# A change to a kernel

A Trainium2 kernel in raw Bass. Each change is traced through the code before it is run; then its result is given, and at the end why.

## The inputs

From the reference program:

~~~python
kernel_name = 'mk_seq_postln_d2_jaxref_r8_ab6b9d'
~~~

The reference program's inputs, by name, type and shape:

~~~text
L0_attn_x: float32 [32, 256, 128]
L0_attn_Wq: float32 [128, 128]
L0_attn_bq: float32 [128]
L0_attn_Wk: float32 [128, 128]
L0_attn_bk: float32 [128]
L0_attn_Wv: float32 [128, 128]
L0_attn_bv: float32 [128]
L0_attn_Wo: float32 [128, 128]
L0_attn_bo: float32 [128]
L0_attn_rel_emb: float32 [255, 8]
L0_ffn_w_gate: float32 [128, 8]
L0_ffn_b_gate: float32 [8]
L0_ffn_W1: float32 [8, 128, 512]
L0_ffn_b1: float32 [8, 512]
L0_ffn_W2: float32 [8, 512, 128]
L0_ffn_b2: float32 [8, 128]
L1_attn_W_in: float32 [512, 128]
L1_attn_conv_w: float32 [256, 4]
L1_attn_conv_b: float32 [256]
L1_attn_W_x: float32 [96, 256]
L1_attn_W_dt: float32 [256, 64]
L1_attn_b_dt: float32 [256]
L1_attn_A_log: float32 [256, 16]
L1_attn_Dp: float32 [256]
L1_attn_W_out: float32 [128, 256]
L1_ffn_w_gate: float32 [352, 128]
L1_ffn_w_up: float32 [352, 128]
L1_ffn_w_down: float32 [128, 352]
~~~

## The kernel

This version passes the check below. Parts that the changes do not touch are left out, as marked.

~~~python
import concourse.bass as bass
from concourse import mybir
from contextlib import ExitStack
FP32 = mybir.dt.float32
BF16 = mybir.dt.bfloat16
I32 = mybir.dt.int32
U32 = mybir.dt.uint32
ALU = mybir.AluOpType
ACT = mybir.ActivationFunctionType
AX = mybir.AxisListType.X
P = 128
D = 128
B, L = 32, 256
N = B * L
NT = N // P
TPB = L // P
EPS = 1e-5
def make_identity(nc, ident, ready):
    nc.gpsimd.memset(ident[:], 1.0).then_inc(ready, 1)
    nc.gpsimd.wait_ge(ready, 1)
    nc.gpsimd.affine_select(out=ident[:], in_=ident[:], compare_op=ALU.is_equal, fill=0.0, base=0,
                            pattern=[[-1, P]], channel_multiplier=1).then_inc(ready, 1)
def starts(b):
    return isinstance(b, int) and b == 0
H, DH = 16, 8
HH = H // 2
G = 16
STEPS = L // G
# ... lines 29 to 31 left out
RELW = L + STEPS - 1
def relative_row(delta):
    r = delta + MAX_SEQ - 1
# ... lines 35 to 37 left out
def attention(nc, x, wq, bq, wk, bk, wv, bv, wo, bo, rel_tab, x1_all):
    sem = nc.alloc_semaphore
    with ExitStack() as memory:
        sb = lambda name, shape, dt=FP32: memory.enter_context(nc.sbuf_tensor(name, shape, dt))
        ps = lambda name, shape: memory.enter_context(nc.psum_tensor(name, shape, FP32))
# ... lines 43 to 51 left out
        ident = sb("ident_a", [P, P])
# ... lines 53 to 56 left out
        xT = sb("xT", [P, L])
        qT = sb("qT", [P, L])
        kT = sb("kT", [P, 2, L])
        v_exp = sb("v_exp", [P, 2, TPB, 4, 160])
        q_rel = sb("q_rel", [P, 2, H, L])
        q_blk = sb("q_blk", [P, 2, H, L])
        clipped = sb("clipped", [P, 2, 2, L])
        neg_s = sb("neg_s", [P, 2, 2, L])
        neg_max = sb("neg_max", [P, 2, 2])
        probs = sb("probs", [P, 2, 2, L])
        probsT = sb("probsT", [P, 2, TPB, H, L])
# ... lines 68 to 70 left out
        norm_sb = sb("norm_sb", [P, L])
        ctxT = sb("ctxT", [P, L])
# ... lines 73 to 78 left out
        ps_qk = ps("ps_qk", [P, 2, 2, L])
        ps_rel = ps("ps_rel", [P, 2, 2, L])
        ps_T = ps("ps_T", [P, 2, TPB, 2, P])
        ps_m = ps("ps_m", [P, 2, L])
        ps_c = ps("ps_c", [P, 2, L])
        q_dram = nc.dram_tensor("q_dram", [2, P, L], FP32).ap()
# ... lines 85 to 106 left out
        def lagged(b, par, a, lag):
            return (b, par, a - lag) if a >= lag else (b - 1, 1 - par, a - lag + STEPS)
        with nc.Block() as block:
            @block.sync
            def _(sp):
# ... lines 112 to 116 left out
                def load_x(b, par):
                    sp.dma_start(x_st[:, par], x[bass.ds(b * L, L), :].rearrange("(t p) d -> p t d", p=P)).then_inc(x_in, 16)
# ... lines 119 to 128 left out
                def body(b, par, first, last):
                    if first:
# ... lines 131 to 138 left out
                    if not last:
                        if not first:
# ... lines 141 to 147 left out
                batches(sp, lambda b, par, first, last: body(b, par, first, last))
            @block.gpsimd
            def _(pool):
                make_identity(nc, ident, ident_ok)
# ... lines 152 to 156 left out
                hs = head_sel[:].rearrange("p (h d) -> p h d", d=DH)
                nc.gpsimd.affine_select(out=hs, in_=hs, compare_op=ALU.is_ge, fill=0.0, base=0,
                                        pattern=[[-G, HH], [0, DH]], channel_multiplier=1).then_inc(consts, 1)
                pool.wait_ge(consts, 4)
                nc.gpsimd.affine_select(out=hs, in_=hs, compare_op=ALU.is_ge, fill=0.0, base=G - 1,
# ... lines 162 to 167 left out
                def finish(b, par):
# ... lines 169 to 171 left out
                    for hh in range(2):
                        last = nc.gpsimd.tensor_tensor(
                            r_msk[:, hh], r_inv[:, 3, :, hh].unsqueeze(1).to_broadcast([P, G, STEPS]),
                            group_mask[:].unsqueeze(2).to_broadcast([P, G, STEPS]), ALU.mult)
                    last.then_inc(rmsk_ok, 1)
                    pool.wait_ge(var_ok, b + 1)
                    nc.gpsimd.tensor_tensor(rstd[:, 0], mv[:, :, 1], cst[:, 0, :], ALU.add).then_inc(pool_chain, 1)
                    pool.wait_ge(pool_chain, b + 1)
                    nc.gpsimd.tensor_tensor(rstd[:, 1], rstd[:, 0], cst[:, 1, :], ALU.pow).then_inc(rstd_ok, 1)
                def body(b, par, first, last):
                    if not first:
# ... lines 183 to 187 left out
            def _(act):
                act.wait_ge(weights_in, 16 * (N_WEIGHTS - 1))
                def turned_x(b):
# ... lines 191 to 193 left out
                    nc.scalar.copy(xT[:], ps_m[:, 0, :]).then_inc(xt_sb, 1)
# ... lines 195 to 209 left out
                def evac(b, par, a):
                    act.wait_ge(t_done, b * STEPS + a + 1)
                    out = probsT[:, par].rearrange("p t h (g s) -> p (t h) g s", s=STEPS)[:, :, :, a]
                    nc.scalar.copy(out, ps_T[:, a % 2].rearrange("p t k (h g) -> p (t k h) g", g=G)).then_inc(evac_done, 1)
                def norm(b):
                    act.wait_ge(norm_ps, b + 1)
                    nc.scalar.copy(norm_sb[:], ps_c[:, 1, :]).then_inc(norm_ok, 1)
                def body(b, par, first, last):
                    if first:
                        turned_x(0)
                        query(0)
                    for a in range(STEPS):
                        if a >= 1 or not first:
                            exp(*lagged(b, par, a, 1))
                        if a >= 2 or not first:
                            evac(*lagged(b, par, a, 2))
# ... lines 226 to 229 left out
                        if a == 6 and not first:
# ... lines 231 to 238 left out
            def _(dve):
# ... lines 240 to 242 left out
                def key(b, par):
                    dve.wait_ge(q_sb, b + 1)
                    nc.vector.tensor_scalar(kT[:, par], ps_m[:, 1, :], bk_col[:, 0:1], KSCALE, ALU.add, ALU.mult).then_inc(k_sb, 1)
                def value(b, par):
# ... lines 247 to 249 left out
                    for t in range(TPB):
                        last = nc.vector.tensor_tensor(
                            v_exp[:, par, t].rearrange("p q (r c) -> p (q r) c", c=40)[:, :, 0:DH],
                            ps_m[:, 0, t * D:(t + 1) * D].rearrange("p (h d) -> p h d", d=DH),
                            bv_rep[:].rearrange("p (h d) -> p h d", d=DH), ALU.add)
# ... lines 255 to 266 left out
                def add(b, par, a):
                    for hh in range(2):
                        last = nc.vector.tensor_tensor_reduce(
                            out=neg_s[:, a % 2, hh], in0=clipped[:, a % 2, hh], in1=ps_rel[:, a % 2, hh], scale=-1.0,
                            scalar=3.0e38, op0=ALU.add, op1=ALU.min, accum_out=neg_max[:, a % 2, hh:hh + 1])
                    last.then_inc(add_done, 1)
                def inverse(b, par):
# ... lines 274 to 279 left out
                    nc.vector.tensor_tensor(r_inv[:, 1], r_inv[:, 0], rs, ALU.mult).then_inc(post_chain, 1)
# ... lines 281 to 285 left out
                    nc.vector.tensor_tensor(r_inv[:, 3], r_inv[:, 0], r_inv[:, 2], ALU.mult).then_inc(rinv_ok, 1)
                def context(b, par):
                    dve.wait_ge(norm_ok, b + 1)
                    dve.wait_ge(ctx_ps, b + 1)
                    nc.vector.tensor_tensor(ctxT[:], ps_c[:, 0, :], norm_sb[:], ALU.mult).then_inc(ctx_ok, 1)
                def statistics(b):
# ... lines 292 to 294 left out
                    nc.vector.tensor_tensor(res[:], ps_c[:, 1, :].rearrange("p (t d) -> p t d", d=D),
                                            x1_all[:, bass.ds(b * TPB, TPB), :], ALU.add).then_inc(post_chain, 1)
# ... lines 297 to 305 left out
                def normalize(b):
                    dve.wait_ge(rstd_ok, b + 1)
                    for t in range(TPB):
                        last = nc.vector.tensor_scalar(x1_all[:, bass.ds(b * TPB + t, 1), :], res[:, t:t + 1], mv[:, t, 0:1],
                                                       rstd[:, 1, t:t + 1], ALU.subtract, ALU.mult)
                    last.then_inc(x1_ok, 1)
                def body(b, par, first, last):
                    if first:
                        key(0, 0)
                        value(0, 0)
                    for a in range(STEPS):
                        clip(b, par, a)
                        if a >= 1 or not first:
                            add(*lagged(b, par, a, 1))
                        if not first:
# ... lines 321 to 332 left out
                    if last:
# ... lines 334 to 336 left out
                        add(b, par, STEPS - 1)
# ... lines 338 to 343 left out
            def _(pe):
# ... lines 345 to 348 left out
                def project(b, par, part):
                    if part == 0:
# ... lines 351 to 353 left out
                        for t in range(TPB):
                            last = nc.tensor.transpose(ps_m[:, 0, t * P:(t + 1) * P], x_st[:, par, t], ident[:])
# ... lines 356 to 366 left out
                def scores(b, par, a):
# ... lines 368 to 380 left out
                    for hh in range(2):
                        last = nc.tensor.matmul(ps_rel[:, a % 2, hh], cols(q_rel, hh), rel_sb[:, STEPS - 1 - a:STEPS - 1 - a + L],
                                                start=True, stop=True)
                    last.then_inc(rel_done, 1)
                def turn(b, par, a):
# ... lines 386 to 389 left out
                    for t in range(TPB):
                        for hh in range(2):
                            last = nc.tensor.transpose(ps_T[:, a % 2, t, hh], probs[:, a % 2, hh, t * P:(t + 1) * P], ident[:])
# ... lines 393 to 418 left out
                def body(b, par, first, last):
                    if first:
                        for part in range(3):
                            project(0, 0, part)
                    for a in range(STEPS):
                        scores(b, par, a)
                        if a >= 2 or not first:
                            turn(*lagged(b, par, a, 2))
                        if not last and a in (2, 4, 8):
                            project(b + 1, 1 - par, (2, 4, 8).index(a))
                        if not first:
# ... lines 430 to 442 left out
E, M = 8, 512
# ... lines 444 to 448 left out
def experts(nc, x1_all, w_gate, b_gate, packed_w, x2_dram):
    with ExitStack() as memory:
        sb = lambda name, shape, dt=FP32: memory.enter_context(nc.sbuf_tensor(name, shape, dt))
        ps = lambda name, shape: memory.enter_context(nc.psum_tensor(name, shape, FP32))
# ... lines 453 to 455 left out
        ident = sb("ident_e", [P, P])
        before = sb("before", [P, P])
# ... lines 458 to 476 left out
        total = sb("total", [P, E])
# ... lines 478 to 504 left out
        ps_y = ps("ps_y", [P, 2, 4 * P])
# ... lines 506 to 535 left out
        with nc.Block() as block:
# ... lines 537 to 576 left out
            def _(pool):
                make_identity(nc, ident, ident_ok)
# ... lines 579 to 604 left out
                def inverse_deviation(q):
                    c = slice(q * n, (q + 1) * n)
                    pool.wait_ge(e_var_ok, q + 1)
                    nc.gpsimd.tensor_tensor(rstd[:, 0, c], mv[:, c, 1], cst[:, 0, c], ALU.add).then_inc(e_pool, 1)
# ... lines 609 to 616 left out
            def _(act):
                def turn4(i, par):
# ... lines 619 to 621 left out
                    nc.scalar.copy(xT4[:, par], ps_t[:, par]).then_inc(turned_sb, 1)
# ... lines 623 to 625 left out
                def turned_rows(i, par):
# ... lines 627 to 629 left out
                    nc.scalar.copy(rowsT[:, par], ps_t[:, par, 0:P]).then_inc(rowsT_sb, 1)
# ... lines 631 to 640 left out
            def _(dve):
# ... lines 642 to 647 left out
                def group(i, par):
                    dve.wait_ge(logit_ps, i + 1)
                    nc.vector.tensor_tensor(logits[:, bass.ds(i * 4, 4), :], ps_l[:, par, 0:4 * E].rearrange("p (t e) -> p t e", e=E),
                                            bg_rep[:].unsqueeze(1).to_broadcast([P, 4, E]), ALU.add).then_inc(logit_sb, 1)
# ... lines 652 to 661 left out
                per_e = lambda t: t[:].unsqueeze(2).to_broadcast([P, NT, E])
# ... lines 663 to 667 left out
                nc.vector.tensor_tensor(marked[:], marked[:], rank_w[:].unsqueeze(1).to_broadcast([P, NT, E]), ALU.mult).then_inc(route, 1)
# ... lines 669 to 674 left out
                nc.vector.tensor_tensor_scan(flat(cum), flat(keep), flat(onehot), 0.0, ALU.mult, ALU.add).then_inc(route, 1)
# ... lines 676 to 678 left out
                nc.vector.tensor_scalar(total[:], ps_l[:, 1, 0:E], float(P - 1), None, ALU.add).then_inc(route, 1)
                dve.wait_ge(route, 7)
                nc.vector.tensor_copy(padded_i[:], total[:]).then_inc(route, 1)
# ... lines 682 to 686 left out
                nc.vector.tensor_tensor_scan(ends[:], ones[:, 0:E], padded[:], 0.0, ALU.mult, ALU.add).then_inc(route, 1)
# ... lines 688 to 690 left out
                nc.vector.scalar_tensor_tensor(base[:], base[:], -1.0, ps_l[:, 0, 0:E], ALU.add, ALU.add).then_inc(route, 1)
                dve.wait_ge(route, 13)
                nc.vector.tensor_tensor(cum[:], cum[:], base[:].unsqueeze(2).to_broadcast([P, E, NT]), ALU.add).then_inc(route, 1)
                dve.wait_ge(route, 14)
                nc.vector.tensor_tensor(cum[:], cum[:], onehot[:], ALU.mult).then_inc(route, 1)
                dve.wait_ge(route, 15)
                nc.vector.tensor_reduce(slot_f[:], cum[:].rearrange("p e t -> p t e"), AX, ALU.add).then_inc(route, 1)
                dve.wait_ge(route, 16)
                nc.vector.tensor_copy(slot_i[:], slot_f[:]).then_inc(slots_ok, 1)
                nc.vector.tensor_tensor(past[:], tile_row[:].unsqueeze(2).to_broadcast([1, SLOT_TILES + 1, E]),
                                        ends[0:1].unsqueeze(1).to_broadcast([1, SLOT_TILES + 1, E]), ALU.is_ge).then_inc(e_tile, 1)
                dve.wait_ge(e_tile, 1)
                nc.vector.tensor_reduce(tile_e_f[:], past[:], AX, ALU.add).then_inc(e_tile, 1)
# ... lines 704 to 706 left out
                nc.vector.tensor_reduce(denom[:], expd[:], AX, ALU.add).then_inc(e_tile, 1)
# ... lines 708 to 717 left out
                def tile(i, par, g, gp, j):
# ... lines 719 to 723 left out
                    nc.vector.tensor_tensor(y_st[:, gp, j], ps_y[:, par, 0:D], b2_st[par], ALU.add).then_inc(y_ok, 1)
# ... lines 725 to 727 left out
                for q in range(4):
                    c = slice(q * n, (q + 1) * n)
                    dve.wait_ge(gathered[q], 16 * n)
                    nc.vector.tensor_tensor(y_all[:, c], y_all[:, c], route_p[:, c].unsqueeze(2).to_broadcast([P, n, D]),
                                            ALU.mult).then_inc(summed, 1)
                    dve.wait_ge(summed, 2 * q + 1)
                    nc.vector.tensor_tensor(x1_all[:, c], x1_all[:, c], y_all[:, c], ALU.add).then_inc(summed, 1)
# ... lines 735 to 743 left out
                    for t in range(q * n, (q + 1) * n):
                        last = nc.vector.tensor_scalar(x1_all[:, t], x1_all[:, t], mv[:, t, 0:1], rstd[:, 1, t:t + 1],
                                                       ALU.subtract, ALU.mult)
                    last.then_inc(norm_ok, 1)
            @block.tensor
            def _(pe):
# ... lines 750 to 752 left out
                def turn4(i, par):
# ... lines 754 to 756 left out
                    for t in range(4):
                        last = nc.tensor.transpose(ps_t[:, par, t * P:(t + 1) * P], x_stage[:, par, t], ident[:])
# ... lines 759 to 780 left out
                def turn(i, par, g, gp, j):
# ... lines 782 to 785 left out
                    nc.tensor.transpose(ps_t[:, par, 0:P], rows[:, gp, j], ident[:]).then_inc(rowsT_ps, 1)
                def up(i, par):
                    pe.wait_ge(rowsT_sb, i + 1)
                    pe.wait_ge(w_ok, i + 1)
                    if not early(i):
                        pe.wait_ge(hid_ok, i - 1)
                    for c in range(MC):
                        last = nc.tensor.matmul(ps_h[:, par, c], w1_st[par][:, c], rowsT[:, par], start=True, stop=True)
                    last.then_inc(hid_ps, 1)
                def down(i, par):
                    pe.wait_ge(hid_ok, i + 1)
                    if not early(i):
                        pe.wait_ge(y_ok, i - 1)
                    for c in range(MC):
                        last = nc.tensor.matmul(ps_y[:, par, 0:D], hidden[:, par, c], w2_st[par][:, c],
                                                start=(c == 0), stop=(c == MC - 1))
                    last.then_inc(y_ps, 1)
                def tile(i, par, g, gp, j):
                    turn(i, par, g, gp, j)
                    if not starts(i):
                        down(i - 1, 1 - par)
                    up(i, par)
                sorted_tiles(pe, tile)
                down(SLOT_TILES - 1, 1)
DI, DS, DR, KC = 256, 16, 64, 4
CH = DI // P
BC = 2 * DS
SQ = 2
# ... lines 814 to 819 stand in the diff
        sb = lambda name, shape, dt=FP32: memory.enter_context(nc.sbuf_tensor(name, shape, dt))
        ps = lambda name, shape: memory.enter_context(nc.psum_tensor(name, shape, FP32))
        sem = nc.alloc_semaphore
        ident = sb("ident_s", [P, P])
        w_in_sb = sb("w_in_sb", [P, 2 * DI])
        conv_sb = sb("conv_sb", [P, KC, DI])
        w_conv = sb("w_conv", [P, KC, DI])
        conv_b_sb = sb("conv_b_sb", [P, CH])
        w_x_sb = sb("w_x_sb", [P, CH, DR + BC])
        w_bc3 = sb("w_bc3", [P, CH, 3, BC])
        w_dt_sb = sb("w_dt_sb", [DR + 1, DI])
        a_sb = sb("a_sb", [P, 3, CH, DS])
        d_sb = sb("d_sb", [P, CH])
        w_out_sb = sb("w_out_sb", [P, CH, D])
        pick = sb("pick", [3 * BC, BC, P], BF16)
        x_st = sb("x_st_s", [P, 2, RT, D])
        xT = sb("xT_s", [P, SQ, PAD + L])
        ex = sb("ex", [P, CH, TR])
        den = sb("den", [P, CH, TR])
        xc = sb("xc", [P, 2, CH, TR])
        sz = sb("sz", [P, 2, CH, TR])
        dpre = sb("dpre", [DR + 1, TR])
        bc_f = sb("bc_f", [3 * BC, TR])
        bc_m = sb("bc_m", [3 * BC, TR], BF16)
        bc_r = sb("bc_r", [3 * BC, TR])
        bc_lo = sb("bc_lo", [3 * BC, TR], BF16)
# ... lines 846 to 856 stand in the diff
        stats = sb("stats_s", [P, RT, 6])
        spare = sb("spare_s", [P, 1])
        mv = sb("mv_s", [P, RT, 2])
        rstd = sb("rstd_s", [P, 2, RT])
        cst = sb("cst_s", [P, 2, RT])
        ps_b = ps("ps_b", [P, 2, TR])
        ps_cc = ps("ps_cc", [P, 2, TR])
        ps_y = ps("ps_ys", [P, CH, TR])
        ps_p = ps("ps_p", [P, CH, TR])
        names = ("s_weights_in", "s_ident_ok", "s_consts", "w_ready", "a_ready",
                 "s_x_in", "s_xt_ps", "s_xt_sb", "conv_ps", "xc_ok", "z_ps", "sz_ok",
                 "bc_ps", "bc_act", "dpre_ok", "bc_pool", "bc3_ok", "dt_ps", "soft_ok", "delta_ok", "soft_dve",
                 "b_ps", "c_ps", "decay_ok", "c_ok", "bx_ok", "scan_ok", "prod_ok", "y_ps_n",
                 "yv_ok", "gated_ok", "out_ps", "s_chain", "s_act", "s_var_ok", "s_pool", "s_rstd_ok", "x3_ok")
        (weights_in, ident_ok, consts, w_ready, a_ready,
         x_in, xt_ps, xt_sb, conv_ps, xc_ok, z_ps, sz_ok,
         bc_ps, bc_act, dpre_ok, bc_pool, bc3_ok, dt_ps, soft_ok, delta_ok, soft_dve,
         b_ps, c_ps, decay_ok, c_ok, bx_ok, scan_ok, prod_ok, y_ps_n,
         yv_ok, gated_ok, out_ps, chain_s, act_s, var_ok, pool_s, rstd_ok, x3_ok) = (sem(n) for n in names)
        WEIGHTS = 8
        def rounds(engine, body):
            body(0, 0, True, False)
            body(1, 1, False, False)
            with engine.Fori(2, ROUNDS - 3, 2) as r:
# ... lines 881 to 884 left out
        def lagged(r, par, n, lag):
            return (r, par, n - lag) if n >= lag else (r - 1, 1 - par, n - lag + DS)
        AT_X, AT_CONV, AT_Z, AT_OUT, AT_BC, AT_DT = 0, 1, 5, 7, 9, 11
        with nc.Block() as block:
            @block.sync
            def _(sp):
# ... lines 891 to 898 left out
                def load(r, par):
                    sp.dma_start(x_st[:, par], x2_dram[bass.ds(r * TR, TR), :].rearrange("(t p) d -> p t d", p=P)).then_inc(x_in, 16)
                def body(r, par, first, last):
                    if first:
                        load(0, 0)
                    if not last:
                        sp.wait_ge(x_in, 16 * (r + 1))
                        if not first:
                            sp.wait_ge(xt_ps, r)
                        sp.wait_ge(weights_in, 16 * WEIGHTS)
                        load(r + 1, 1 - par)
                rounds(sp, body)
            @block.gpsimd
            def _(pool):
                make_identity(nc, ident, ident_ok)
                nc.gpsimd.memset(pick[:], 0.0).then_inc(consts, 1)
                nc.gpsimd.memset(cst[:, 0, :], EPS).then_inc(consts, 1)
                nc.gpsimd.memset(cst[:, 1, :], -0.5).then_inc(consts, 1)
                for k in range(3):
                    pool.wait_ge(consts, 3 + k)
                    nc.gpsimd.affine_select(out=pick[:], in_=pick[:], compare_op=ALU.not_equal, fill=1.0, base=-BC * k,
                                            pattern=[[-1, BC], [0, P]], channel_multiplier=1).then_inc(consts, 1)
                def split(r, par):
                    pool.wait_ge(bc_act, 2 * (r + 1))
                    nc.gpsimd.tensor_tensor(bc_m[:], bc_f[:], bc3[:, par], ALU.subtract).then_inc(bc_pool, 1)
                    nc.gpsimd.tensor_tensor(bc_r[:], bc_f[:], bc3[:, par], ALU.subtract).then_inc(bc_pool, 1)
                    pool.wait_ge(bc_pool, 3 * r + 2)
                    nc.gpsimd.tensor_tensor(bc_lo[:], bc_r[:], bc_m[:], ALU.subtract).then_inc(bc_pool, 1)
                def product(r, par, n):
# ... lines 928 to 937 stand in the diff
                        pool.wait_ge(out_ps, r)
                    nc.gpsimd.tensor_tensor(gated[:], yv[:], sz[:, par], ALU.mult).then_inc(gated_ok, 1)
                def inverse_deviation(r):
                    pool.wait_ge(var_ok, r + 1)
                    nc.gpsimd.tensor_tensor(rstd[:, 0], mv[:, :, 1], cst[:, 0], ALU.add).then_inc(pool_s, 1)
                    pool.wait_ge(pool_s, r + 1)
                    nc.gpsimd.tensor_tensor(rstd[:, 1], rstd[:, 0], cst[:, 1], ALU.pow).then_inc(rstd_ok, 1)
                def body(r, par, first, last):
                    if first:
# ... lines 947 to 953 stand in the diff
                        if n == AT_BC + 1 and not last:
                            split(r + 1, 1 - par)
                    if last:
                        gate(r, par)
                        inverse_deviation(r)
                rounds(pool, body)
            @block.scalar
            def _(act):
                act.wait_ge(weights_in, 16 * WEIGHTS)
                nc.scalar.activation(a_sb[:, 1], a_sb[:, 0], ACT.Exp).then_inc(a_ready, 1)
                act.wait_ge(a_ready, 2)
                act.wait_ge(w_ready, 4)
                def turned(r):
                    act.wait_ge(xt_ps, r + 1)
                    if not starts(r):
                        act.wait_ge(z_ps, r)
                    nc.scalar.copy(xT[:, :, PAD:], ps_p[:, 0].rearrange("p (s t) -> p s t", t=L)).then_inc(xt_sb, 1)
                def activated(r, par):
                    act.wait_ge(conv_ps, r + 1)
                    for h in range(CH):
                        last = nc.scalar.activation(xc[:, par, h], ps_p[:, h], ACT.Silu, bias=conv_b_sb[:, h:h + 1])
                    last.then_inc(xc_ok, 1)
                def z_activated(r, par):
                    act.wait_ge(z_ps, r + 1)
                    if not starts(r) and not (isinstance(r, int) and r == 1):
                        act.wait_ge(gated_ok, r - 1)
                    nc.scalar.activation(sz[:, par], ps_p[:], ACT.Silu).then_inc(sz_ok, 1)
                def small(r, par):
                    act.wait_ge(bc_ps, r + 1)
                    if not starts(r):
                        act.wait_ge(bc3_ok, r)
                        act.wait_ge(b_ps, (r - 1) * DS)
                        act.wait_ge(dt_ps, r)
                    nc.scalar.copy(bc_f[:], ps_p[0:3 * BC, 0]).then_inc(bc_act, 1)
                    nc.scalar.copy(bc3[:, par], ps_p[0:3 * BC, 0]).then_inc(bc_act, 1)
                    nc.scalar.copy(dpre[0:DR], ps_p[0:DR, 1]).then_inc(dpre_ok, 1)
                def softplus(r):
                    act.wait_ge(dt_ps, r + 1)
                    if not starts(r):
                        act.wait_ge(delta_ok, r)
                    nc.scalar.activation(ex[:], ps_p[:], ACT.Abs).then_inc(act_s, 1)
                    act.wait_ge(act_s, r * 2 + 1)
                    nc.scalar.activation(den[:], ex[:], ACT.Exp, scale=-1.0).then_inc(act_s, 1)
                    act.wait_ge(act_s, r * 2 + 2)
                    nc.scalar.activation(ex[:], den[:], ACT.Ln, bias=1.0).then_inc(soft_ok, 1)
                def decays(r, par, n):
# ... lines 1000 to 1015 stand in the diff
                    if n == AT_CONV + KC - 1:
                        activated(r, par)
                    if n == AT_Z:
                        z_activated(r, par)
                    if n == AT_BC:
                        small(r, par)
                    if n == AT_DT:
                        softplus(r)
                def body(r, par, first, last):
                    if first:
                        for n in range(DS):
                            prepare(0, 0, n)
                    for n in range(DS):
                        decays(r, par, n)
                        if not last:
                            prepare(r + 1, 1 - par, n)
                rounds(act, body)
            @block.vector
            def _(dve):
                for t in (xT[:, :, 0:PAD], dpre[DR:DR + 1], decay[:, :, :, :, 0:1]):
                    nc.vector.memset(t, 1.0 if t is not None and t.shape[0] == 1 else 0.0).then_inc(w_ready, 1)
                dve.wait_ge(weights_in, 16 * WEIGHTS)
                nc.vector.tensor_tensor(w_conv[:], w_in_sb[:, 0:DI].unsqueeze(1).to_broadcast([P, KC, DI]), conv_sb[:], ALU.mult)
                nc.vector.tensor_copy(w_bc3[:], w_x_sb[:, :, DR:].unsqueeze(2).to_broadcast([P, CH, 3, BC])).then_inc(w_ready, 1)
                dve.wait_ge(a_ready, 1)
                nc.vector.tensor_scalar_mul(a_sb[:, 2], a_sb[:, 1], -1.0).then_inc(a_ready, 1)
                dve.wait_ge(w_ready, 4)
                def parts(r, par):
                    dve.wait_ge(bc_pool, 3 * (r + 1))
                    nc.vector.tensor_copy(bc3[BC:2 * BC, par], bc_m[BC:2 * BC])
                    nc.vector.tensor_copy(bc3[2 * BC:3 * BC, par], bc_lo[2 * BC:3 * BC]).then_inc(bc3_ok, 1)
                def deltas(r, par):
                    dve.wait_ge(soft_ok, r + 1)
# ... lines 1049 to 1067 stand in the diff
                        dve.wait_ge(gated_ok, r)
                    for h in range(CH):
                        last = nc.vector.scalar_tensor_tensor(yv[:, h], xc[:, par, h], d_sb[:, h:h + 1], ps_y[:, h], ALU.mult, ALU.add)
                    last.then_inc(yv_ok, 1)
                def statistics(r):
                    dve.wait_ge(out_ps, r + 1)
                    nc.vector.tensor_tensor(res[:], ps_p[:, 0].rearrange("p (t d) -> p t d", d=D),
                                            x_all[:, bass.ds(r * RT, RT), :], ALU.add).then_inc(chain_s, 1)
                    dve.wait_ge(chain_s, 2 * r + 1)
                    for t in range(RT):
                        last = nc.vector.bn_stats(stats[:, t], res[:, t])
                    last.then_inc(chain_s, 1)
                    dve.wait_ge(chain_s, 2 * r + 2)
                    nc.vector.memset(spare[:], 0.0)
                    for t in range(RT):
                        last = nc.vector.bn_aggr(mv[:, t], stats[:, t])
                    last.then_inc(var_ok, 1)
                def normalize(r):
                    dve.wait_ge(rstd_ok, r + 1)
                    for t in range(RT):
                        last = nc.vector.tensor_scalar(x_all[:, bass.ds(r * RT + t, 1), :], res[:, t:t + 1], mv[:, t, 0:1],
                                                       rstd[:, 1, t:t + 1], ALU.subtract, ALU.mult)
                    last.then_inc(x3_ok, 1)
                def prepare(r, par, n):
                    if n == AT_BC + 2:
                        parts(r, par)
                    if n == AT_DT + 1:
                        deltas(r, par)
                def body(r, par, first, last):
# ... lines 1097 to 1105 stand in the diff
                        if n == AT_OUT + 1 and not first:
                            statistics(r - 1)
                        if n == AT_OUT + 3 and not first:
                            normalize(r - 1)
                    if last:
                        skip(r, par)
                        statistics(r)
                        normalize(r)
                rounds(dve, body)
            @block.tensor
            def _(pe):
                pe.wait_ge(weights_in, 16 * WEIGHTS)
                pe.wait_ge(ident_ok, 2)
                pe.wait_ge(consts, 6)
                pe.wait_ge(w_ready, 4)
                def turn(r, par):
                    pe.wait_ge(x_in, 16 * (r + 1))
                    if not starts(r):
                        pe.wait_ge(delta_ok, r)
                    for t in range(RT):
                        last = nc.tensor.transpose(ps_p[:, 0, t * P:(t + 1) * P], x_st[:, par, t], ident[:])
                    last.then_inc(xt_ps, 1)
                def conv(r, k):
                    if k == 0:
                        pe.wait_ge(xt_sb, r + 1)
                    for h in range(CH):
                        last = nc.tensor.matmul(ps_p[:, h], w_conv[:, k, h * P:(h + 1) * P], xT[:, :, k:k + L],
# ... lines 1133 to 1135 left out
                def z_rows(r):
                    pe.wait_ge(xc_ok, r + 1)
                    for h in range(CH):
                        last = nc.tensor.matmul(ps_p[:, h], w_in_sb[:, DI + h * P:DI + (h + 1) * P], xT[:, :, PAD:], start=True, stop=True)
                    last.then_inc(z_ps, 1)
                def small(r, par):
                    pe.wait_ge(sz_ok, r + 1)
                    if not (starts(r) or isinstance(r, int) and r == 1):
                        pe.wait_ge(chain_s, 2 * (r - 2) + 1)
                    for h in range(CH):
                        nc.tensor.matmul(ps_p[0:3 * BC, 0], w_bc3[:, h].rearrange("p k c -> p (k c)"), xc[:, par, h], start=(h == 0), stop=(h == CH - 1))
                    for h in range(CH):
                        last = nc.tensor.matmul(ps_p[0:DR, 1], w_x_sb[:, h, 0:DR], xc[:, par, h], start=(h == 0), stop=(h == CH - 1))
                    last.then_inc(bc_ps, 1)
                def dt_rows(r):
                    pe.wait_ge(dpre_ok, r + 1)
                    for h in range(CH):
                        last = nc.tensor.matmul(ps_p[:, h], w_dt_sb[:, h * P:(h + 1) * P], dpre[:], start=True, stop=True)
                    last.then_inc(dt_ps, 1)
                def spread(r, par, n):
                    g = r * DS + n
                    if n == 0:
                        pe.wait_ge(bc3_ok, r + 1)
                    if not (starts(r) and n < 2):
                        pe.wait_ge(bx_ok, g - 1)
                    nc.tensor.matmul(ps_b[:, n % 2], pick[:, n], bc3[:, par], start=True, stop=True).then_inc(b_ps, 1)
                    if not (starts(r) and n < 2):
                        pe.wait_ge(c_ok, g - 1)
                    nc.tensor.matmul(ps_cc[:, n % 2], pick[:, DS + n], bc3[:, par], start=True, stop=True).then_inc(c_ps, 1)
                def total(r, par, n):
                    g = r * DS + n
                    pe.wait_ge(prod_ok, g + 1)
# ... lines 1168 to 1174 stand in the diff
                    for t in range(RT):
                        for h in range(CH):
                            last = nc.tensor.matmul(ps_p[:, 0, t * D:(t + 1) * D], gated[:, h, t * P:(t + 1) * P], w_out_sb[:, h],
                                                    start=(h == 0), stop=(h == CH - 1))
                    last.then_inc(out_ps, 1)
                def prepare(r, par, n):
                    if n == AT_X:
                        turn(r, par)
                    if AT_CONV <= n < AT_CONV + KC:
                        conv(r, n - AT_CONV)
                    if n == AT_Z:
                        z_rows(r)
                    if n == AT_BC:
                        small(r, par)
                    if n == AT_DT:
                        dt_rows(r)
                def body(r, par, first, last):
                    if first:
                        for n in range(DS):
                            prepare(0, 0, n)
                    for n in range(DS):
# ... lines 1196 to 1210 stand in the diff
    import numpy as np
    g = lambda n: np.asarray(inputs["L1_attn_" + n])
    w_dt = np.concatenate([g("W_dt").T, g("b_dt").reshape(1, DI)], axis=0)
    halves = lambda v: v.reshape(CH, P).T
    return {
        "w_inT": g("W_in").T, "conv_rep": np.broadcast_to(g("conv_w").T.reshape(1, KC, DI), (P, KC, DI)),
        "conv_b": halves(g("conv_b")), "w_xT": g("W_x").T, "w_dtT": w_dt, "a_log": g("A_log"), "d_skip": halves(g("Dp")),
        "w_outT": g("W_out").T,
    }
FI = 352
BK = 16
FC3 = [(0, P), (P, P), (2 * P, FI - 2 * P)]
QT = 4
QROUNDS = NT // QT
XB_, HB_ = QT * D // BK, QT * FI // BK
WB = 2 * 3 * D // BK + FI // BK
EXPONENT = 0x7F800000
HALF_ULP_DOWN = 1.0 - 2.0 ** -23
def quantizer_buffers(sb, name, blocks, buffers=1):
    return {
        "amax": sb(name + "_amax", [P, blocks]),
        "inv": sb(name + "_inv", [P, blocks]),
        "scale": [sb(f"{name}_scale{i}", [P, blocks]) for i in range(buffers)],
        "xn": [sb(f"{name}_xn{i}", [P, blocks * BK]) for i in range(buffers)],
        "magic": [sb(f"{name}_magic{i}", [P, blocks * BK]) for i in range(buffers)],
    }
def per_block(t, blocks):
    return t[:].unsqueeze(2).to_broadcast([P, blocks, BK])
def fp4_scales(nc, dve, done, base, q, blocks, x, i=0):
# ... lines 1240 to 1242 left out
    v.tensor_scalar(scale[:], amax[:], 1.0 / 6.0, 1e-12, ALU.mult, ALU.max).then_inc(done, 1)
# ... lines 1244 to 1248 left out
    v.tensor_tensor(xn[:].rearrange("p (b k) -> p b k", k=BK), x, per_block(inv, blocks), ALU.mult).then_inc(done, 1)
# ... lines 1250 to 1252 left out
    v.tensor_scalar(magic[:], magic[:], 1.0, 0.75 * 2.0 ** 23, ALU.max, ALU.mult).then_inc(done, 1)
def fp4_ffn(nc, x_all, w_gate, w_up, w_down, out):
    with ExitStack() as memory:
        sb = lambda name, shape, dt=FP32: memory.enter_context(nc.sbuf_tensor(name, shape, dt))
        ps = lambda name, shape: memory.enter_context(nc.psum_tensor(name, shape, FP32))
        sem = nc.alloc_semaphore
        ident = sb("ident_f", [P, P])
# ... lines 1260 to 1303 left out
        with nc.Block() as block:
# ... lines 1305 to 1324 left out
            def _(pool):
                make_identity(nc, ident, ident_ok)
# ... lines 1327 to 1330 left out
                def x_round(r):
# ... lines 1332 to 1335 left out
                    nc.gpsimd.tensor_tensor(xn[:], xn[:], magic[:], ALU.add).then_inc(pool_x, 1)
# ... lines 1337 to 1339 left out
                    nc.gpsimd.tensor_tensor(x_hat[:].rearrange("p (b k) -> p b k", k=BK), xn[:].rearrange("p (b k) -> p b k", k=BK),
                                            per_block(qx["scale"][0], XB_), ALU.mult).then_inc(x_hat_ok, 1)
                def h_round(r, par):
                    pool.wait_ge(h_chain, 7 * (r + 1))
                    xn, magic = qh["xn"][par], qh["magic"][par]
                    nc.gpsimd.tensor_tensor(xn[:], xn[:], magic[:], ALU.add).then_inc(pool_h, 1)
                    pool.wait_ge(pool_h, r + 1)
                    nc.gpsimd.tensor_tensor(xn[:], xn[:], magic[:], ALU.subtract).then_inc(h_q, 1)
                def inverse_deviation(r):
                    pool.wait_ge(var_ok, r + 1)
                    nc.gpsimd.tensor_tensor(rstd[:, 0], mv[:, :, 1], cst[:, 0], ALU.add).then_inc(pool_f, 1)
# ... lines 1351 to 1363 left out
            def _(act):
                act.wait_ge(w_turned, 1)
                nc.scalar.copy(guT[:, 0], ps_g[:, 0, 0:3 * P])
                nc.scalar.copy(guT[:, 1], ps_g[:, 1, 0:3 * P])
                for c, (a, n) in enumerate(FC3):
                    last = nc.scalar.copy(downT[0:n, c], ps_u[0:n, 0, c * P:(c + 1) * P])
# ... lines 1370 to 1377 left out
                def h_turned_out(r):
                    for c, (a, n) in enumerate(FC3):
# ... lines 1380 to 1382 left out
                        nc.scalar.copy(h_hatT[0:n, c], ps_t[0:n, (c + c // 2) % 2]).then_inc(hT_ok, 1)
                def x_turned_out(r):
# ... lines 1385 to 1387 left out
                    nc.scalar.copy(x_hatT[:], ps_x[:]).then_inc(xT_ok, 1)
# ... lines 1389 to 1398 left out
            def _(dve):
# ... lines 1400 to 1403 left out
                nc.vector.tensor_tensor(qw["xn"][0][:], qw["xn"][0][:], qw["magic"][0][:], ALU.add).then_inc(w_chain, 1)
# ... lines 1405 to 1407 left out
                nc.vector.tensor_tensor(blocks(w_raw), blocks(qw["xn"][0]), per_block(qw["scale"][0], WB), ALU.mult).then_inc(w_chain, 1)
# ... lines 1409 to 1413 left out
                def products(r):
                    for t in range(QT):
# ... lines 1416 to 1418 left out
                        last = nc.vector.tensor_tensor(h[:, t * FI:(t + 1) * FI], silu[:, t % 2], ps_u[:, t % 2, 0:FI], ALU.mult)
# ... lines 1420 to 1423 left out
                def h_scale(r, par):
# ... lines 1425 to 1427 left out
                    nc.vector.tensor_tensor(h_hat[:].rearrange("p t (b k) -> p (t b) k", k=BK), qh["xn"][par][:].rearrange("p (b k) -> p b k", k=BK),
                                            per_block(qh["scale"][par], HB_), ALU.mult).then_inc(h_hat_ok, 1)
                def statistics(r):
                    dve.wait_ge(down_ps, r + 1)
                    nc.vector.tensor_tensor(res[:], ps_d[:].rearrange("p (t d) -> p t d", d=D),
                                            x_all[:, bass.ds(r * QT, QT), :], ALU.add).then_inc(f_chain, 1)
# ... lines 1434 to 1442 left out
                def normalize(r, par):
# ... lines 1444 to 1446 left out
                    for t in range(QT):
                        nc.vector.tensor_scalar(y[:, par, t], res[:, t], mv[:, t, 0:1], rstd[:, 1, t:t + 1],
                                                ALU.subtract, ALU.mult).then_inc(y_ok, 1)
# ... lines 1450 to 1468 left out
            def _(pe):
                pe.wait_ge(ident_ok, 2)
                pe.wait_ge(w_chain, 10)
                for m in range(2):
                    for c in range(3):
                        at = (m * 3 + c) * D
                        nc.tensor.transpose(ps_g[:, m, c * P:(c + 1) * P], w_raw[:, at:at + D], ident[:])
                for c, (a, n) in enumerate(FC3):
                    last = nc.tensor.transpose(ps_u[0:n, 0, c * P:(c + 1) * P], w_raw[:, 6 * D + a:6 * D + a + n], ident[:])
                last.then_inc(w_turned, 1)
                pe.wait_ge(wT_ok, 1)
                def turn_x(r):
# ... lines 1481 to 1483 left out
                    for t in range(QT):
                        last = nc.tensor.transpose(ps_x[:, t * P:(t + 1) * P], x_hat[:, t * D:(t + 1) * D], ident[:])
# ... lines 1486 to 1496 left out
                def turn_h(r):
                    pe.wait_ge(h_hat_ok, r + 1)
                    for c, (a, n) in enumerate(FC3):
# ... lines 1500 to 1502 left out
                        elif not starts(r):
                            pe.wait_ge(hT_ok, 3 * r)
                        for t in range(QT):
                            last = nc.tensor.transpose(ps_t[0:n, bank, t * P:(t + 1) * P], h_hat[:, t, a:a + n], ident[:])
# ... lines 1507 to 1527 left out
def host_layout_ffn(inputs):
    return {"w_gate": inputs["L1_ffn_w_gate"], "w_up": inputs["L1_ffn_w_up"], "w_down": inputs["L1_ffn_w_down"]}
def host_layout_attention(inputs):
    import numpy as np
    emb = np.asarray(inputs["L0_attn_rel_emb"])
    rows = np.array([[relative_row(STEPS * g + STEPS - 1 - c) for c in range(RELW)] for g in range(G)])
    return {
        "x": np.asarray(inputs["L0_attn_x"]).reshape(N, D),
        "wq": inputs["L0_attn_Wq"], "bq": np.asarray(inputs["L0_attn_bq"]).reshape(D, 1),
        "wk": inputs["L0_attn_Wk"], "bk": np.asarray(inputs["L0_attn_bk"]).reshape(D, 1),
        "wv": inputs["L0_attn_Wv"], "bv": np.asarray(inputs["L0_attn_bv"]).reshape(1, D),
        "wo": inputs["L0_attn_Wo"], "bo": np.asarray(inputs["L0_attn_bo"]).reshape(1, D),
        "rel_tab": emb[rows].transpose(0, 2, 1).reshape(P, RELW),
    }
def host_layout_experts(inputs):
    import numpy as np
    w1, w2, b1, b2 = (np.asarray(inputs["L0_ffn_" + n]) for n in ("W1", "W2", "b1", "b2"))
# ... lines 1545 to 1550 left out
    return {"w_gate": inputs["L0_ffn_w_gate"], "b_gate": np.asarray(inputs["L0_ffn_b_gate"]).reshape(1, E), "packed_w": packed}
# ... lines 1552 to 1558 left out
def kernel(**inputs):
# ... lines 1560 to 1564 left out
    for stage, layout in (("attn", host_layout_attention), ("moe", host_layout_experts), ("scan", host_layout_scan), ("ffn", host_layout_ffn)):
        args = {}
        for name, a in layout(inputs).items():
# ... lines 1568 to 1574 left out
    return result.results[0]["out_0"].reshape(B, L, D)
~~~

## The check

Each version is built for the chip and then run in the instruction-level simulator with its race detector on. The run must end, and the outputs must be finite and agree with the reference within bounds. A version can fail by a data race, a semaphore race, a deadlock, NaN or inf, wrong values, a read of memory that it has not written, or a refusal by the build. The simulator fills memory that was never written with NaN and refuses most reads of bytes that still belong to an earlier tile.

## Change 1, to the kernel above

~~~diff
--- before.py
+++ after.py
@@ -814,6 +814,8 @@
 TR = SQ * L
 RT = TR // P
 ROUNDS = N // TR
+NBUF = 4
+LAG = 3
 PAD = KC - 1
 def selective_scan(nc, x_all, x2_dram, w_inT, conv_rep, conv_b, w_xT, w_dtT, a_log, d_skip, w_outT):
     with ExitStack() as memory:
@@ -846,11 +848,11 @@
         bc3 = sb("bc3", [3 * BC, 2, TR], BF16)
         delta = sb("delta", [P, 2, CH, TR])
         u = sb("u", [P, 2, CH, TR])
-        decay = sb("decay", [P, 2, CH, SQ, L])
-        bx = sb("bx", [P, 2, CH, TR])
-        hs = sb("hs", [P, 2, CH, TR])
-        c_rep = sb("c_rep", [P, 2, TR])
-        prod = sb("prod", [P, 2, CH, TR])
+        decay = sb("decay", [P, NBUF, CH, SQ, L])
+        bx = sb("bx", [P, NBUF, CH, TR])
+        hs = sb("hs", [P, NBUF, CH, TR])
+        c_rep = sb("c_rep", [P, NBUF, TR])
+        prod = sb("prod", [P, NBUF, CH, TR])
         yv = sb("yv", [P, CH, TR])
         gated = sb("gated", [P, CH, TR])
         res = sb("res_s", [P, RT, D])
@@ -928,10 +930,10 @@
                     g = r * DS + n
                     pool.wait_ge(scan_ok, g + 1)
                     pool.wait_ge(c_ok, g + 1)
-                    if not (starts(r) and n < 2):
-                        pool.wait_ge(y_ps_n, g - 1)
-                    nc.gpsimd.tensor_tensor(prod[:, n % 2], hs[:, n % 2],
-                                            c_rep[:, n % 2].unsqueeze(1).to_broadcast([P, CH, TR]), ALU.mult).then_inc(prod_ok, 1)
+                    if not (starts(r) and n < NBUF):
+                        pool.wait_ge(y_ps_n, g - NBUF + 1)
+                    nc.gpsimd.tensor_tensor(prod[:, n % NBUF], hs[:, n % NBUF],
+                                            c_rep[:, n % NBUF].unsqueeze(1).to_broadcast([P, CH, TR]), ALU.mult).then_inc(prod_ok, 1)
                 def gate(r, par):
                     pool.wait_ge(yv_ok, r + 1)
                     if not starts(r):
@@ -947,7 +949,7 @@
                         split(0, 0)
                     for n in range(DS):
                         product(r, par, n)
-                        if n == 2 and not first:
+                        if n == LAG and not first:
                             gate(r - 1, 1 - par)
                         if n == AT_OUT + 2 and not first:
                             inverse_deviation(r - 1)
@@ -1000,16 +1002,16 @@
                     g = r * DS + n
                     if n == 0:
                         act.wait_ge(delta_ok, r + 1)
-                    if not (starts(r) and n < 2):
-                        act.wait_ge(scan_ok, g - 1)
+                    if not (starts(r) and n < NBUF):
+                        act.wait_ge(scan_ok, g - NBUF + 1)
                     for h in range(CH):
-                        last = nc.scalar.activation(decay[:, n % 2, h, :, 1:], delta[:, par, h].rearrange("p (s t) -> p s t", t=L)[:, :, 1:],
+                        last = nc.scalar.activation(decay[:, n % NBUF, h, :, 1:], delta[:, par, h].rearrange("p (s t) -> p s t", t=L)[:, :, 1:],
                                                     ACT.Exp, scale=a_sb[:, 2, h, n:n + 1])
                     last.then_inc(decay_ok, 1)
                     act.wait_ge(c_ps, g + 1)
-                    if not (starts(r) and n < 2):
-                        act.wait_ge(prod_ok, g - 1)
-                    nc.scalar.copy(c_rep[:, n % 2], ps_cc[:, n % 2]).then_inc(c_ok, 1)
+                    if not (starts(r) and n < NBUF):
+                        act.wait_ge(prod_ok, g - NBUF + 1)
+                    nc.scalar.copy(c_rep[:, n % NBUF], ps_cc[:, n % 2]).then_inc(c_ok, 1)
                 def prepare(r, par, n):
                     if n == AT_X:
                         turned(r)
@@ -1049,19 +1051,23 @@
                     nc.vector.scalar_tensor_tensor(delta[:, par], ps_p[:], 0.0, ex[:], ALU.max, ALU.add).then_inc(delta_ok, 1)
                     dve.wait_ge(delta_ok, r + 1)
                     nc.vector.tensor_tensor(u[:, par], delta[:, par], xc[:, par], ALU.mult).then_inc(soft_dve, 1)
-                def scan(r, par, n):
+                def inputs(r, par, n):
                     g = r * DS + n
                     if n == 0:
                         dve.wait_ge(soft_dve, r + 1)
                     dve.wait_ge(b_ps, g + 1)
-                    nc.vector.tensor_tensor(bx[:, n % 2], u[:, par], ps_b[:, n % 2].unsqueeze(1).to_broadcast([P, CH, TR]),
+                    if not (starts(r) and n < NBUF):
+                        dve.wait_ge(scan_ok, g - NBUF + 1)
+                    nc.vector.tensor_tensor(bx[:, n % NBUF], u[:, par], ps_b[:, n % 2].unsqueeze(1).to_broadcast([P, CH, TR]),
                                             ALU.mult).then_inc(bx_ok, 1)
+                def scan(r, par, n):
+                    g = r * DS + n
                     dve.wait_ge(bx_ok, g + 1)
                     dve.wait_ge(decay_ok, g + 1)
-                    if not (starts(r) and n < 2):
-                        dve.wait_ge(prod_ok, g - 1)
-                    nc.vector.tensor_tensor_scan(hs[:, n % 2].rearrange("p h t -> p (h t)"), decay[:, n % 2].rearrange("p h s t -> p (h s t)"),
-                                                 bx[:, n % 2].rearrange("p h t -> p (h t)"), 0.0, ALU.mult, ALU.add).then_inc(scan_ok, 1)
+                    if not (starts(r) and n < NBUF):
+                        dve.wait_ge(prod_ok, g - NBUF + 1)
+                    nc.vector.tensor_tensor_scan(hs[:, n % NBUF].rearrange("p h t -> p (h t)"), decay[:, n % NBUF].rearrange("p h s t -> p (h s t)"),
+                                                 bx[:, n % NBUF].rearrange("p h t -> p (h t)"), 0.0, ALU.mult, ALU.add).then_inc(scan_ok, 1)
                 def skip(r, par):
                     dve.wait_ge(y_ps_n, (r + 1) * DS)
                     if not starts(r):
@@ -1097,9 +1103,14 @@
                     if first:
                         for n in range(DS):
                             prepare(0, 0, n)
+                        inputs(0, 0, 0)
                     for n in range(DS):
+                        if n < DS - 1:
+                            inputs(r, par, n + 1)
+                        elif not last:
+                            inputs(r + 1, 1 - par, 0)
                         scan(r, par, n)
-                        if n == 2 and not first:
+                        if n == LAG and not first:
                             skip(r - 1, 1 - par)
                         if not last:
                             prepare(r + 1, 1 - par, n)
@@ -1168,7 +1179,7 @@
                     if n == 0 and not starts(r):
                         pe.wait_ge(yv_ok, r)
                     for h in range(CH):
-                        last = nc.tensor.matmul(ps_y[:, h], ident[:], prod[:, n % 2, h], start=(n == 0), stop=(n == DS - 1))
+                        last = nc.tensor.matmul(ps_y[:, h], ident[:], prod[:, n % NBUF, h], start=(n == 0), stop=(n == DS - 1))
                     last.then_inc(y_ps_n, 1)
                 def output(r):
                     pe.wait_ge(gated_ok, r + 1)
@@ -1196,15 +1207,15 @@
                         spread(r, par, n)
                         if not last:
                             prepare(r + 1, 1 - par, n)
-                        if n >= 2 or not first:
-                            total(*lagged(r, par, n, 2))
+                        if n >= LAG or not first:
+                            total(*lagged(r, par, n, LAG))
                         if n == AT_OUT and not first:
                             if not last:
                                 pe.wait_ge(sz_ok, r + 2)
                             output(r - 1)
                     if last:
-                        total(r, par, DS - 2)
-                        total(r, par, DS - 1)
+                        for n in range(DS - LAG, DS):
+                            total(r, par, n)
                         output(r)
                 rounds(pe, body)
 def host_layout_scan(inputs):
~~~

### Trace

1. The diff, hunk by hunk.
 - Constants: adds `NBUF = 4` and `LAG = 3`.
 - Buffers: `decay`, `bx`, `hs`, `c_rep`, `prod` go from 2 to 4 slots. PSUM `ps_b`, `ps_cc` stay at 2.
 - Pool `product`: slot `n % NBUF`, `y_ps_n` wait at `g - NBUF + 1`.
 - Pool `body`: `gate(r - 1)` moves from step 2 to step `LAG`.
 - Act `decays`: slots and the `scan_ok` and `prod_ok` thresholds.
 - DVE: `scan` splits into `inputs` (writes `bx`, reads `ps_b`) and `scan`. `inputs` gains a `scan_ok` wait.
 - DVE `body`: `inputs` runs one step ahead of `scan`, and `skip(r - 1)` moves to step 3.
 - PE `total`: slot `n % NBUF`.
 - PE `body`: `total` lags by 3, with a tail of three totals.

2. Space. One slot of `decay`, `bx`, `hs` or `prod` is 2*512*4 = 4096 B, and one of `c_rep` is 2048 B. Growth is 4*2*4096 + 2*2048 = 36864 B. The declarations in `selective_scan` after the change sum as follows.
 - Weights, constants and `pick`: 22928 B.
 - `x_st`, `xT`, `ex`, `den`, `xc`, `sz`: 4096+2072+4096+4096+8192+8192 = 30744 B.
 - `dpre` through `bc3`: 2048+2048+1024+2048+1024+2048 = 10240 B.
 - `delta`, `u`: 16384 B.
 - The five widened buffers: 4*16384+8192 = 73728 B.
 - `yv`, `gated`, `res` and small ones: 10436 B.
 The total is 164460 B. With `x_all` ([P, NT, D], 32768 B) it is 197228 B, against roughly 208 KiB = 212992 B usable as the Trainium skill's SBUF page gives it. It fits, as far as printed allocations show.

3. Slot reuse in SBUF. Take g = 4, slot 0.
 - `inputs` waits `scan_ok >= 1`: scan 0 has finished reading `bx` slot 0.
 - `decays` waits `scan_ok >= 1` for `decay`, and `prod_ok >= 1` for `c_rep`.
 - `scan` waits `prod_ok >= 1`: product 0 has read `hs` slot 0.
 - `product` waits `y_ps_n >= 1`: total 0 has read `prod` slot 0.
 For g = 21 (round 1, n = 5) each threshold is 18, meaning item 17, the same slot 1. Since DS = 16 is a multiple of 4, `n % NBUF` equals `g % NBUF` across rounds. Slots close.

4. Are the column zeros of `decay` written in all four slots? The memset takes `decay[:, :, :, :, 0:1]`, covering the whole slot axis, and the activations write only `1:`. All four are initialised, and `dve.wait_ge(w_ready, 4)` precedes the scans. Closed.

5. PSUM slots, still two. `spread` for g waits `bx_ok >= g - 1`, so input g-2 has read `ps_b[:, n % 2]`. It waits `c_ok >= g - 1` before `ps_cc`. Each slot is 512 fp32, one bank. With `inputs` ahead, DVE reads bank (g+1)%2 after `b_ps >= g + 2`. No concurrent write of that bank is possible. Closed.

6. Round 0 by hand. The DVE prologue ends with `inputs(0, 0, 0)`, waiting `b_ps >= 1`. PE gives it at n = 0 after its own prologue.
 - DVE n = 0: `inputs(0,0,1)` needs `b_ps >= 2`, PE spread 1. PE at n = 0 does `prepare(1,1,0)`, i.e. `turn`, with `delta_ok >= 1`, already met. No total runs yet.
 - DVE n = 3: `inputs` 4 needs `b_ps >= 5`, i.e. PE step 4. PE step 3 runs `total(0,0,0)` first: it needs `prod_ok >= 1`, and `n == 0 and not starts(r)` is false for r = 0. Product 0 needs scan 0, already issued. Passes.
 - DVE n = 15: `inputs(1, 1, 0)` needs `soft_dve >= 2`, set by `deltas` at n = 12, and `b_ps >= 17`. PE must pass step 15 (`total` 12, `prod_ok >= 13`, with scan 12 issued), then spread 16, whose `bc3_ok >= 2` came at n = 11.
 Round 0 completes on DVE and PE.

7. Does DVE running ahead stall a `prepare` chain? At n = 11 `parts` needs `bc_pool >= 6`, produced by pool after product 10, which needs scan 10, issued earlier. At n = 12 `deltas` needs `soft_ok >= 2`; ACT issues that at step 11 after `dt_ps` from PE step 11. `inputs` 13 at DVE n = 12 needs PE step 13, and PE step 12 has only `total` 9 as a DVE-dependent wait. Closed.

8. Round 1, the boundary chain. `total(*lagged(1, 1, n, 3))`: n = 0, 1, 2 give round 0 totals 13, 14, 15, so `y_ps_n` reaches 16 after PE step 2. At n = 3 the call is `total(1, 1, 0)`. It carries `if n == 0 and not starts(r): pe.wait_ge(yv_ok, r)`, so PE waits `yv_ok >= 1`. Who increments it? Only `skip`: `last.then_inc(yv_ok, 1)`. The first is `skip(0, 0)`, called by DVE in round 1 under `if n == LAG and not first`, at n = 3.

9. Does DVE reach that `skip`? Its step 3 in round 1 is, in order:
 - `inputs(r, par, n + 1)` = `inputs(1, 1, 4)`, g = 20, `dve.wait_ge(b_ps, 21)`;
 - `scan(1, 1, 3)`;
 - `skip(0, 0)`.
 The 21st `b_ps` increment is the matmul of `spread(1, 1, 4)`. PE issues it at step 4, after step 3's `spread`, `prepare` and `total(1, 1, 0)`. Spreads issued so far are 16 + 4 = 20, so `b_ps` stands at 20.
 PE waits for `yv_ok >= 1` before spread 20, while DVE waits for `b_ps >= 21` before `skip`. A semaphore wait blocks everything later in its stream. That is a closed cycle.

10. Could another path break it? `b_ps` is incremented only in `spread`, and `yv_ok` only in `skip`; neither has another caller at that point. Before the change, `scan(2)` at step 2 needed no spread later than spread 2, which PE issued before `total(r, 0)`, so `skip` followed freely. Moving `skip` and the lag together keeps that pairing, but the one-ahead `inputs` now stands before `skip` and needs the next PE step. The cycle does not depend on timing.

11. Remaining places. `gate` at pool n = 3 waits `yv_ok`, so it is stuck too; ACT's `z_activated` at n = 5 would wait `gated_ok` behind it. The PE tail totals `range(DS - LAG, DS)` are items 13, 14, 15, matching lag 3. `inputs` as a local name in DVE shadows nothing used there.

12. Weighing. Slot reuse, PSUM reuse, space and initialisation close, and round 0 runs through. The one fault is certain on every schedule: in round 1, step 3, PE holds at `wait_ge(yv_ok, 1)` and DVE at `wait_ge(b_ps, 21)`. The forecast is a deadlock, with no race or wrong value found to come before it.

Verdict before the run: it deadlocks (chance of passing: 2 in 100).

### Result

The version deadlocked.

~~~text
DeadlockException: Deadlock detected!
simulate(): machine quiescent with 40 timeline(s) still parked — deadlock:
  core 0 I-5726: parked on SemWait { wait: SyncWait { sync_type: semaphore, id: 180, ant_name: Some("s_xt_ps"), wait_mode: sem_ge_reg, wait_value: None, wait_reg: Some("SP_SP_rounds_fori_5715_i_snap_5718") }, receive_overhead_ns: 0 }
  core 0 I-5858: parked on SemWait { wait: SyncWait { sync_type: semaphore, id: 200, ant_name: Some("scan_ok"), wait_mode: sem_ge_imm, wait_value: Some(20), wait_reg: None }, receive_overhead_ns: 8 }
  core 0 I-6498: parked on SemWait { wait: SyncWait { sync_type: semaphore, id: 196, ant_name: Some("c_ps"), wait_mode: sem_ge_imm, wait_value: Some(21), wait_reg: None }, receive_overhead_ns: 4 }
  core 0 I-7304: parked on SemWait { wait: SyncWait { sync_type: semaphore, id: 195, ant_name: Some("b_ps"), wait_mode: sem_ge_imm, wait_value: Some(21), wait_reg: None }, receive_overhead_ns: 11 }
  core 0 I-8381: parked on SemWait { wait: SyncWait { sync_type: semaphore, id: 203, ant_name: Some("yv_ok"), wait_mode: sem_ge_imm, wait_value: Some(1), wait_reg: None }, receive_overhead_ns: 29 }
[cut]
~~~

## Trying a fix

Step 9 found it: I-7304, `b_ps` at 21, is DVE's `inputs(1, 1, 4)`; I-8381, `yv_ok` at 1, is PE's `total(1, 1, 0)`. The rest is cut. A repair must place `skip` before that look-ahead; `y_ps_n >= 16` already comes from PE step 2.

~~~diff
--- before.py
+++ after.py
@@ -1106,4 +1106,6 @@
                         inputs(0, 0, 0)
                     for n in range(DS):
+                        if n == LAG and not first:
+                            skip(r - 1, 1 - par)
                         if n < DS - 1:
                             inputs(r, par, n + 1)
@@ -1111,6 +1113,4 @@
                             inputs(r + 1, 1 - par, 0)
                         scan(r, par, n)
-                        if n == LAG and not first:
-                            skip(r - 1, 1 - par)
                         if not last:
                             prepare(r + 1, 1 - par, n)
~~~

DVE reaches `skip(0, 0)` after `inputs(1, 1, 3)`, whose `b_ps >= 20` comes from PE's step 3 `spread`, before the `yv_ok` wait. PE then issues spread 20. `activated` still follows `skip` through PE's conv chain, so `xc` stays ordered. `small` at step 9 needs `statistics` at DVE step 8, which needs only spread 9, issued earlier. No count or space changes. The left-out loop lines and later rounds, hidden by the first fault, remain the risk. Chance of passing: 90 in 100.

The patched version passed the check.

The run confirms that the deadlock is gone with every widened buffer kept; the patched version was not run on a chip. The patch cures the fault. It gives up one overlap: in step 3 `inputs` now queues behind `skip`. "must place `skip` before that look-ahead" is too strong: `total` could lag further, though `activated` may then need its own wait for `skip` before it writes `xc` (untried). "needs only spread 9" is false: `statistics` also waits `out_ps`. "through PE's conv chain" guesses at the left-out `conv_ps` raise.

## Why change 1 failed

The rule comes from the code: a wait blocks its stream, so two queues hang when each one's raise stands behind the other's wait. Before the change `skip` stood at step 2, and `scan` needed no spread later than that step's. A chip would hang too (not run there). The Trainium skill's page Debugging Trainium Hangs names unsatisfiable semaphore waits as a cause.

The trace in hindsight. Steps 8 and 9 decided it, and the message bears them out.

Step 7 is false in "PE step 12 has only `total` 9 as a DVE-dependent wait": in round 0 `spread` 12 also waits `bx_ok` 11, already issued by then, so the step still closes.

Step 11 is false in "`gate` at pool n = 3 waits `yv_ok`, so it is stuck too": the pool never reaches `gate`. `product(1, 1, 3)` needs `scan_ok` 20, and scan 19 stands behind the blocked `inputs`; the message shows that wait.

The result settles that round 0 runs through, and the patched version's pass that no later round hid a second fault from this check. The space sum recounts to 197228 B for the printed allocations of `selective_scan` and `x_all`.

To carry over. When one engine's work is moved a step ahead in a software pipeline, recheck every wait between engines, those at the round boundary included: find which step of the producer the early work needs, and whether the producer first waits, directly or through other engines, for something that the moved engine raises only after the early work.
